# A change to a kernel

A Trainium2 kernel in raw Bass. Each change is traced through the code before it is run; then its result is given, and at the end why.

## The inputs

From the reference program:

~~~python
kernel_name = 'mk_adj_resnorm_d2_adj_512_e12ae5'
~~~

The reference program's inputs, by name, type and shape:

~~~text
x: float32 [4096, 512]
adj: float32 [4096, 4096]
L0_gnn_weight: float32 [512, 512]
L0_gnn_weight_u: float32 [4, 128, 1]
L0_gnn_weight_v: float32 [4, 128, 1]
L0_gnn_bias: float32 [1, 512]
L0_gnn_proj_w: float32 [512, 512]
L0_gnn_proj_b: float32 [512]
L1_gnn_weight: float32 [512, 512]
L1_gnn_bias: float32 [512]
L1_gnn_node_w: float32 [512, 1]
L1_gnn_edge_w: float32 [512, 512]
~~~

## The kernel

This version passes the check below. Parts that the changes do not touch are left out, as marked.

~~~python
import numpy as np
import concourse.bass as bass
from concourse import mybir
from contextlib import ExitStack
FP32 = mybir.dt.float32
F16 = mybir.dt.float16
BF16 = mybir.dt.bfloat16
U32 = mybir.dt.uint32
ALU = mybir.AluOpType
ACT = mybir.ActivationFunctionType
AX = mybir.AxisListType
RMAX = bass.bass_isa.ReduceOp.max
RADD = bass.bass_isa.ReduceOp.add
P = 128
N = 4096
D = 512
H = 4
DH = D // H
NT = N // P
KT = D // P
IC = 512
NIC = N // IC
IT = IC // P
XW = DH + 1
XP = DH + 2
NQ = NT // 4
EPS = 1e-5
SHIFT = 40.0
DEN = 1024.0
# ... lines 30 to 40 left out
def build(nc, x, adj, w0, wu, wv, b0, pw, pb, w1, b1, nw, ew, out):
    ctx = ExitStack()
    with ctx:
        def sem(name):
            return ctx.enter_context(nc.semaphore(name))
        y0_dram = nc.dram_tensor("y0_scratch", [N, D], FP32).ap()
        x1_dram = nc.dram_tensor("x1_scratch", [N, D], FP32).ap()
        f2_dram = nc.dram_tensor("f2_scratch", [H * NT, P], FP32).ap()
# ... lines 49 to 53 left out
        k.qm = keep("qm", [P, 2, H, NT], FP32, 4)
        k.score = keep("score", [P, NT], FP32, 4)
        k.small = keep("small", [P, 32], FP32, 4)
        k.at = keep.at
        k.bank = [ctx.enter_context(nc.psum_tensor(f"bank{i}", [P, 512], FP32)) for i in range(8)]
# ... lines 59 to 65 left out
def wait_apart(eng, done, value, passed):
    eng.wait_ge(done, value)
    eng.sem_inc(passed, 1)
def flat(ap):
    return ap.rearrange("p a n -> p (a n)")
X_BYTES = H * NT * 2 * 2 * XP * 2
def project0(nc, sem, k, x, w0, wu, wv, b0, pw, pb, y0_dram):
# ... lines 73 to 84 left out
    ident, bank = k.ident, k.bank
    w_in, c_in, id_done, bias_done = sem("p0_w_in"), sem("p0_c_in"), sem("p0_id_done"), sem("p0_bias_done")
    x_loaded = [sem(f"p0_x_loaded{i}") for i in range(4)]
    y_stored = [sem(f"p0_y_stored{i}") for i in range(4)]
    passed = [sem(f"p0_passed{i}") for i in range(3)]
    xb_done, xT_ps, xT_done, mm_s, mm_y = (sem("p0_" + n) for n in ("xb_done", "xT_ps", "xT_done", "mm_s", "mm_y"))
    s_done, y_done, prod_done, f_done = (sem("p0_" + n) for n in ("s_done", "y_done", "prod_done", "f_done"))
    x_t = x.rearrange("(t p) d -> p t d", p=P)
    y_t = y0_dram.rearrange("(t p) d -> p t d", p=P)
    with nc.Block() as block:
        @block.sync
        def _(sp):
# ... lines 97 to 104 left out
            with sp.Fori(1, NT // 4) as q:
                for u in range(4):
                    wait_apart(sp, y_done, q * 4 + u + 1, passed[0])
                    sp.dma_start(y_t[:, bass.ds(q * 4 + (u - 4), 1), :], y_sb[:, u:u + 1, :]).then_inc(y_stored[u], 16)
                    sp.dma_start(x_in[:, u:u + 1, :], x_t[:, bass.ds(q * 4 + u, 1), :]).then_inc(x_loaded[u], 16)
            for u in range(4):
                sp.wait_ge(y_done, NT + u + 1)
                sp.dma_start(y_t[:, NT - 4 + u, :], y_sb[:, u, :]).then_inc(y_stored[u], 16)
            for u in range(4):
                sp.wait_ge(y_stored[u], NT // 4 * 16)
        @block.gpsimd
        def _(pool):
# ... lines 117 to 121 left out
            nc.gpsimd.tensor_tensor(out=bias[:, 0, :], in0=bias[:, 0, :], in1=bias[:, 1, :],
                                    op=ALU.add).then_inc(bias_done, 1)
            pool.wait_ge(bias_done, 1)
# ... lines 125 to 130 left out
        def transpose_tile(pe, q, u):
            pe.wait_ge(x_loaded[u], q * 16 + 16)
            pe.wait_ge(xT_done, q * 4 + u + 1)
            for j in range(KT):
                last = nc.tensor.transpose(bank[u % 2][:, j * P:(j + 1) * P], x_in[:, u, j * P:(j + 1) * P], ident[:])
            last.then_inc(xT_ps, 1)
        def project_tile(pe, q, u):
            pe.wait_ge(xT_done, q * 4 + u + 3)
            pe.wait_ge(s_done, q * 4 + u + 1)
            for j in range(KT):
                last = nc.tensor.matmul(bank[2 + u % 2][:], xT[:, u % 2, j, :], w_sb[:, j, :],
                                        start=(j == 0), stop=(j == KT - 1))
            last.then_inc(mm_s, 1)
            pe.wait_ge(y_done, q * 4 + u + 3)
            for j in range(KT):
                last = nc.tensor.matmul(bank[4 + u % 2][:], xT[:, u % 2, j, :], p_sb[:, j, :],
                                        start=(j == 0), stop=(j == KT - 1))
            last.then_inc(mm_y, 1)
# ... lines 149 to 162 left out
        def _(act):
            act.sem_inc(xT_done, 2)
            act.sem_inc(s_done, 2)
            act.sem_inc(mm_y, 2)
            def copy_xT(q, u):
                act.wait_ge(xT_ps, q * 4 + u + 1)
                act.wait_ge(mm_y, q * 4 + u + 1)
                nc.scalar.activation(xT[:, u % 2, :, :].rearrange("p k n -> p (k n)"), bank[u % 2][:],
                                     ACT.Copy).then_inc(xT_done, 1)
            def copy_s(q, u):
                act.wait_ge(mm_s, q * 4 + u + 1)
                nc.scalar.activation(flat(k.sup[:, bass.ds(q * 4 + u, 1), :]), bank[2 + u % 2][:],
                                     ACT.Copy).then_inc(s_done, 1)
# ... lines 176 to 185 left out
        def _(dve):
            dve.sem_inc(y_done, 4)
            dve.wait_ge(c_in, 64)
            def tile(q, u, first):
                t = q * 4 + u
                dve.wait_ge(s_done, t + 3)
                st = flat(k.sup[:, bass.ds(t, 1), :]) if not isinstance(t, int) else k.sup[:, t, :]
                for i in range(2):
                    last = nc.vector.tensor_tensor(
                        out=prod[:, u % 2, i * H:(i + 1) * H, :].rearrange("p h d -> p (h d)"), in0=st,
                        in1=u_bc[:, i, :], op=ALU.mult)
                last.then_inc(prod_done, 1)
# ... lines 198 to 204 left out
                if not first:
                    dve.wait_ge(y_stored[u], q * 16)
# ... lines 207 to 214 left out
            nc.vector.tensor_reduce(out=k.small[:, 4:5], in_=smax[:], axis=AX.X, op=ALU.max).then_inc(f_done, 1)
            dve.wait_ge(f_done, 2 * NT + 1)
def power_of_two(link, out, peak, room):
    link(lambda v: v.tensor_scalar(out, peak, 1e-30, None, ALU.max))
    link(lambda v: v.reciprocal(out, out))
    link(lambda v: v.tensor_scalar(out, out, room, None, ALU.mult))
    link(lambda v: v.tensor_scalar(out.bitcast(U32), out.bitcast(U32), 0x7F800000, None, ALU.bitwise_and))
def linker(nc, dve, done):
    count = [0]
    def link(step):
        step(nc.vector).then_inc(done, 1)
        count[0] += 1
        dve.wait_ge(done, count[0])
    return link
def scale_support(nc, sem, k, f2_dram):
    k.xs = nc.alloc_sbuf_tensor_at("xs", [P, H, NT, 2, 2, XP], F16, offset=k.at)
    m = Map(nc, k.at + (X_BYTES + 31) // 32 * 32 + NT * D * 4)
    t1 = m("t1", [P, 2, 2, D], FP32, 4)
    arg = m("arg", [P, 2, H, NT], FP32, 4)
# ... lines 234 to 240 stand in the diff
        "local_done", "arg_done", "cs_done", "t1_dve", "t1_pool", "hi_done", "lo_done", "den_done"))
    def fac(mm, t):
        return arg[:, mm, :, bass.ds(t, 1)].broadcast_to([P, H, DH])
    def half(t, mm, part):
        return k.xs[:, :, bass.ds(t, 1), mm, part, 0:DH].rearrange("p h a d -> p (h a) d")
    def sup(t):
        return flat(k.sup[:, bass.ds(t, 1), :]).rearrange("p (h d) -> p h d", h=H)
    with nc.Block() as block:
        @block.tensor
        def _(pe):
            nc.tensor.transpose(bank[0][:, 0:P], f12[:, H:2 * H, :].rearrange("p h t -> p (h t)"),
# ... lines 252 to 258 left out
        def _(pool):
            pool.wait_ge(local_done, 1)
            nc.gpsimd.partition_all_reduce(gmax, peak, P, RMAX).then_inc(g_out, 1)
# ... lines 262 to 269 left out
        def _(act):
            act.wait_ge(f2_ps, 1)
            nc.scalar.activation(f2r, bank[0][:, 0:P], ACT.Copy).then_inc(f2_sb, 1)
# ... lines 273 to 279 left out
            with act.Fori(0, NT // 2) as i:
                for u in range(2):
                    t = i * 2 + u
                    for mm, ready in ((0, t1_dve), (1, t1_pool)):
                        act.wait_ge(ready, t + 1)
                        nc.scalar.activation(half(t, mm, 0), t1[:, u, mm, :].rearrange("p (h d) -> p h d", h=H),
                                             ACT.Copy).then_inc(hi_done, 1)
        @block.vector
        def _(dve):
            link = linker(nc, dve, steps)
            link(lambda v: v.tensor_reduce(out=peak[:, 0:4], in_=f12[:, 0:H, :], axis=AX.X, op=ALU.max))
            dve.sem_inc(local_done, 1)
            dve.sem_inc(lo_done, 4)
            dve.wait_ge(g_out, 1)
            for h in range(H):
                c = gmax[:, h:h + 1]
                nc.vector.tensor_scalar(arg[:, 0, h, :], f12[:, h, :], c, SHIFT, ALU.subtract, ALU.add)
                link(lambda v: v.tensor_scalar(arg[:, 1, h, :], f12[:, h, :], c, SLOPE, ALU.subtract, ALU.mult))
# ... lines 298 to 305 stand in the diff
            link(lambda v: v.tensor_copy(k.qm[:], qb))
            link(lambda v: v.tensor_scalar(arg[:], k.qm[:], 1e-37, None, ALU.max))
            link(lambda v: v.reciprocal(arg[:], arg[:]))
            link(lambda v: v.tensor_tensor(out=key, in0=key, in1=arg[:], op=ALU.mult))
            link(lambda v: v.tensor_scalar(k.qm[:, 1], k.qm[:, 1], -1.0, None, ALU.mult))
            for h in range(H):
                link(lambda v: v.tensor_scalar(arg[:, 0, h, :], f12[:, H + h, :], gmax[:, h:h + 1], 1.0 - SLOPE,
                                               ALU.add, ALU.mult))
            link(lambda v: v.tensor_scalar(arg[:, 1], arg[:, 0], -1.0, 0.0, ALU.mult, ALU.min))
            link(lambda v: v.tensor_scalar(arg[:, 0], arg[:, 0], 0.0, None, ALU.min))
            dve.sem_inc(arg_done, 1)
            dve.wait_ge(e_done, 2)
            link(lambda v: v.tensor_scalar(arg[:], key, DEN, None, ALU.mult))
# ... lines 319 to 323 left out
            dve.sem_inc(cs_done, 1)
            def scaled(t, u):
                dve.wait_ge(lo_done, t * 2 + 1)
                nc.vector.tensor_tensor(out=t1[:, u, 0, :].rearrange("p (h d) -> p h d", h=H), in0=sup(t),
                                        in1=fac(0, t), op=ALU.mult).then_inc(t1_dve, 1)
# ... lines 329 to 331 left out
                    nc.vector.tensor_tensor(out=half(t, mm, 1), in0=t1[:, u, mm, :].rearrange("p (h d) -> p h d", h=H),
                                            in1=half(t, mm, 0), op=ALU.subtract).then_inc(lo_done, 1)
            scaled(0, 0)
            with dve.Fori(0, NT // 2 - 1) as i:
                for u in range(2):
                    scaled(i * 2 + u + 1, (u + 1) % 2)
                    low(i * 2 + u, u)
            scaled(NT - 1, 1)
            low(NT - 2, 0)
            low(NT - 1, 1)
# ... lines 342 to 349 stand in the diff
    part = m("part", [P, IT, XW], FP32, 4)
    dinv = m("dinv", [P, IT], FP32, 4)
    stats = m("stats", [P, IT, 6], FP32, 4)
    mv = m("mv", [P, IT, 2], FP32, 4)
    rstd = m("rstd", [P, IT], FP32, 4)
# ... lines 355 to 372 stand in the diff
    f2_r = f2_dram.rearrange("(h c i) p -> h c (i p)", h=H, i=IT)
    with nc.Block() as block:
        @block.sync
        def _(sp):
# ... lines 377 to 390 stand in the diff
                             ).then_inc(s["y_stored"], 16)
                wait_apart(sp, s["y_stored"], c * 16 + 16, passed[0])
# ... lines 393 to 433 stand in the diff
                            begin = first and t4 == 0 and pt == 0 and i % 3 == 0
                            end = last_quad and t4 == 3 and pt == 1
                            op = nc.tensor.matmul(slot(h % 2, i), mask[:, t4, br, it * P:(it + 1) * P],
                                                  xs[:, h, bass.ds(q * 4 + t4, 1), br, pt, 0:XW].rearrange(
# ... lines 438 to 445 stand in the diff
                for h in range(H):
                    pe.wait_ge(s["acc_free"], c * H + h + 1)
                    t = tr if h == H - 1 else None
                    products(c, h, 0, first=True, tr=t)
                    with pe.Fori(1, NQ - 1) as q:
                        products(c, h, q, tr=t)
                    products(c, h, NQ - 1, last_quad=True, tr=t)
            with pe.Fori(0, NP // 2) as q:
                for u in range(2):
                    transpose_pair(pe, 0, q, u)
            chunk(0, 1)
# ... lines 457 to 476 stand in the diff
                        copy(tr, tr_q, u)
            def read_out(c, h, st):
                hh = c * H + h
                act.wait_ge(s["mask_free"], hh * NT + NT + 4)
                act.wait_ge(s["acc_free"], hh + 2)
                for i in range(IT):
                    last = nc.scalar.activation(part[:, i, :], slot(st, i), ACT.Copy,
                                                scale=k.expo[:, 2, h, bass.ds(c * IT + i, 1)])
                last.then_inc(s["part_done"], 1)
            def deviation(c):
                act.wait_ge(s["mv_done"], c * 2 + 2)
# ... lines 488 to 494 stand in the diff
                    else:
                        signs(c, h, 0)
                        if h:
                            read_out(c, h - 1, (h - 1) % 2)
                    signs(c, h, 1, tr if h == H - 1 else None, 0)
                    if h == 0 and prev is not None:
# ... lines 501 to 508 stand in the diff
            chunk(0, 1, None)
            with act.Fori(1, NIC - 1) as c:
                chunk(c, c + 1, c - 1)
            chunk(NIC - 1, None, NIC - 2)
            read_out(NIC - 1, H - 1, 1)
# ... lines 514 to 547 stand in the diff
                for i in range(IT):
                    nc.vector.scalar_tensor_tensor(
                        out=part[:, i, :], in0=slot(st, IT + i), scalar=k.expo[:, 3, h, bass.ds(c * IT + i, 1)],
# ... lines 551 to 562 stand in the diff
                    ys = y[:, i, h * DH:(h + 1) * DH]
                    last = nc.vector.scalar_tensor_tensor(out=ys, in0=part[:, i, 0:DH], scalar=dinv[:, i:i + 1],
                                                          in1=ys, op0=ALU.mult, op1=ALU.add)
                last.then_inc(s["acc_free"], 1)
            def moments(c):
                dve.wait_ge(s["acc_free"], c * H + H + 2)
                for i in range(IT):
                    last = nc.vector.bn_stats(stats[:, i, :], y[:, i, :])
                last.then_inc(s["stat_done"], 1)
                wait_apart(dve, s["stat_done"], c + 1, passed[2])
                for i in range(IT):
                    last = nc.vector.bn_aggr(mv[:, i, :], stats[:, i, :])
                last.then_inc(s["mv_done"], 1)
                dve.wait_ge(s["mv_done"], c * 2 + 1)
                nc.vector.tensor_scalar(mv[:, :, 1], mv[:, :, 1], EPS, None, ALU.add).then_inc(s["mv_done"], 1)
            def normalize(c):
                dve.wait_ge(s["std_done"], c + 1)
                nc.vector.reciprocal(rstd[:], rstd[:]).then_inc(s["inv_done"], 1)
                dve.wait_ge(s["inv_done"], c + 1)
                for i in range(IT):
# ... lines 583 to 610 stand in the diff
def project1(nc, sem, k, w1, nw, ew, x1_dram):
    m = Map(nc, k.at)
    k.hT = m("hT", [P, 2, KT, N], F16, 2)
    k.v = m("v", [P, 2, NT, D], F16, 2)
    k.free = m.at
    w_sb = m("w1_sb", [P, KT, D], FP32, 4)
    e_sb = m("e1_sb", [P, KT, D], FP32, 4)
    x_in = m("x1_in", [P, 2, IT, D], FP32, 4)
    xT = m("x1T", [P, 2, KT, IC], FP32, 4)
    n_bc = m("n_bc", [P, D], FP32, 4)
    prod = m("prod1", [P, IT, D], FP32, 4)
    assert m.at <= nc.sbuf_usable_end
    bank, ident, small = k.bank, k.ident, k.small
    peak, gmax = small[:, 12:14], small[:, 14:16]
    s_e, s_w, k.inv_e2, k.inv_w = small[:, 16:17], small[:, 17:18], small[:, 18:19], small[:, 19:20]
    steps, w_in, n_in, g_in, g_out, scale_done, xT_ps, xT_done, mm, hi, lo, prod_done, score_done, node_max, \
        node_exp, node_sum = (sem("p2_" + n) for n in (
            "steps", "w_in", "n_in", "g_in", "g_out", "scale_done", "xT_ps", "xT_done", "mm", "hi", "lo",
            "prod_done", "score_done", "node_max", "node_exp", "node_sum"))
    passed = [sem(f"p2_passed{i}") for i in range(3)]
    x_loaded = [sem(f"p2_x_loaded{i}") for i in range(2)]
    x1_r = x1_dram.rearrange("(c i p) d -> p c i d", i=IT, p=P)
    NJ = KT + IT
    with nc.Block() as block:
        @block.sync
        def _(sp):
            sp.dma_start(w_sb[:], w1.rearrange("(k p) d -> p k d", p=P)).then_inc(w_in, 16)
            sp.dma_start(e_sb[:], ew.rearrange("(k p) d -> p k d", p=P)).then_inc(w_in, 16)
            sp.dma_start(n_bc[:], nw.rearrange("d o -> (d o)").partition_broadcast(P)).then_inc(n_in, 16)
            with sp.Fori(0, NIC // 2) as c2:
                for u in range(2):
                    wait_apart(sp, score_done, c2 * 2 + u + 1, passed[0])
# ... lines 643 to 645 left out
        def _(pool):
            pool.wait_ge(g_in, 1)
            nc.gpsimd.partition_all_reduce(gmax, peak, P, RMAX).then_inc(g_out, 1)
            pool.wait_ge(node_max, 1)
            nc.gpsimd.partition_all_reduce(small[:, 21:22], small[:, 20:21], P, RMAX).then_inc(node_max, 1)
            pool.wait_ge(node_exp, 2)
            nc.gpsimd.partition_all_reduce(small[:, 24:25], small[:, 23:24], P, RADD).then_inc(node_sum, 1)
        @block.tensor
        def _(pe):
            def transposes(c2, u):
                c = c2 * 2 + u
                pe.wait_ge(x_loaded[u], c2 * 16 + 16)
                for j in range(KT):
                    pe.wait_ge(xT_done, c * KT + j + 1)
                    for i in range(IT):
                        last = nc.tensor.transpose(bank[j % 2][:, i * P:(i + 1) * P],
                                                   x_in[:, u, i, j * P:(j + 1) * P], ident[:])
                    last.then_inc(xT_ps, 1)
            def product(c2, u, j):
                c = c2 * 2 + u
                pe.wait_ge(lo, c * NJ + j + 1)
                for i in range(KT):
# ... lines 668 to 671 left out
                    last = nc.tensor.matmul(bank[2 + j % 4][:], left, right, start=(i == 0), stop=(i == KT - 1))
                last.then_inc(mm, 1)
            def chunk(c2, u, following):
                pe.wait_ge(xT_done, (c2 * 2 + u) * KT + KT + 2)
                for j in range(NJ):
                    product(c2, u, j)
                    if j == 3 and following is not None:
                        transposes(*following)
# ... lines 680 to 692 left out
        def _(act):
            act.sem_inc(xT_done, 2)
            def copies(c2, u):
                c = c2 * 2 + u
                for j in range(KT):
                    act.wait_ge(xT_ps, c * KT + j + 1)
                    nc.scalar.activation(xT[:, u, j, :], bank[j % 2][:], ACT.Copy).then_inc(xT_done, 1)
            def split(c2, u, following):
                for j in range(NJ):
                    act.wait_ge(mm, (c2 * 2 + u) * NJ + j + 1)
                    nc.scalar.activation(place(c2, u, j, 0), bank[2 + j % 4][:], ACT.Copy,
                                         scale=(s_e if j < KT else s_w)).then_inc(hi, 1)
# ... lines 705 to 714 left out
            nc.scalar.activation(k.score[:], k.score[:], ACT.Exp, bias=small[:, 22:23],
                                 accum_out=small[:, 23:24]).then_inc(node_exp, 2)
        @block.vector
        def _(dve):
            dve.sem_inc(lo, 4)
            dve.sem_inc(score_done, 2)
            link = linker(nc, dve, steps)
# ... lines 722 to 725 left out
            dve.sem_inc(g_in, 1)
# ... lines 727 to 730 left out
            dve.sem_inc(scale_done, 1)
            dve.wait_ge(n_in, 16)
            def chunk(c2, u):
                c = c2 * 2 + u
                dve.wait_ge(x_loaded[u], c2 * 16 + 16)
                for i in range(IT):
                    last = nc.vector.tensor_tensor(out=prod[:, i, :], in0=x_in[:, u, i, :], in1=n_bc[:], op=ALU.mult)
                last.then_inc(prod_done, 1)
                for j in range(NJ):
                    dve.wait_ge(hi, c * NJ + j + 1)
                    nc.vector.scalar_tensor_tensor(out=place(c2, u, j, 1), in0=bank[2 + j % 4][:],
                                                   scalar=(s_e if j < KT else s_w), in1=place(c2, u, j, 0),
                                                   op0=ALU.mult, op1=ALU.subtract).then_inc(lo, 1)
                    if j == 0:
                        dve.wait_ge(prod_done, c + 1)
                        nc.vector.tensor_reduce(out=k.score[:, bass.ds(c * IT, IT)], in_=prod[:], axis=AX.X,
                                                op=ALU.add).then_inc(score_done, 1)
# ... lines 748 to 750 left out
            dve.wait_ge(score_done, NIC + 2)
            link(lambda v: v.tensor_reduce(out=small[:, 20:21], in_=k.score[:], axis=AX.X, op=ALU.max))
            dve.sem_inc(node_max, 1)
            dve.wait_ge(node_max, 2)
            link(lambda v: v.tensor_scalar(small[:, 22:23], small[:, 21:22], -1.0, None, ALU.mult))
            dve.sem_inc(node_max, 1)
            dve.wait_ge(node_sum, 1)
            link(lambda v: v.reciprocal(small[:, 25:26], small[:, 24:25]))
            link(lambda v: v.tensor_scalar(k.score[:], k.score[:], small[:, 25:26], k.inv_w, ALU.mult, ALU.mult))
def attend1(nc, sem, k, adj, b1, x1_dram, out):
    m = Map(nc, k.free)
    pr = m("pr", [P, 2, N], FP32, 4)
    NM = 4
    QW = N // NM
    neg = m("neg", [P, NM, QW], FP32, 4)
    pT = m("pT", [P, 2, 2, IC], F16, 2)
    xr = m("xr", [P, 2, D], FP32, 4)
    bias = m("bias1", [P, D], FP32, 4)
    cmax = m("cmax", [P, 2, 8], FP32, 4)
    st = m("st1", [P, 2, 16], FP32, 4)
# ... lines 771 to 777 stand in the diff
    passed = [sem(f"a1_passed{i}") for i in range(3)]
# ... lines 779 to 784 stand in the diff
    with nc.Block() as block:
        @block.sync
        def _(sp):
# ... lines 788 to 794 stand in the diff
                        if not first:
                            wait_apart(sp, s["norm_done"], t + 1, passed[0])
                            sp.dma_start(out_r[:, bass.ds(t - 2, 1), :], xr[:, u:u + 1, :]).then_inc(o_out[u], 16)
                            wait_apart(sp, o_out[u], (t - u) * 8, passed[0])
                        sp.dma_start(xr[:, u:u + 1, :], x1_r[:, bass.ds(t, 1), :]).then_inc(x_in[u], 16)
            tile(0, 0, True)
            tile(1, 1, True)
            with sp.Fori(1, NT // 2) as i2:
                for u in range(2):
                    tile(i2 * 2 + u, u)
# ... lines 805 to 810 left out
        def _(pool):
            pool.wait_ge(s["b_in"], 16)
            with pool.Fori(0, NT // 2) as i2:
                for u in range(2):
                    t = i2 * 2 + u
                    for i in range(NM):
                        wait_apart(pool, neg_in[i], t * 16 + 16, passed[1])
                        nc.gpsimd.tensor_scalar(neg[:, i, :], neg[:, i, :], -1.0, BIG, ALU.add, ALU.mult
                                                ).then_inc(s["neg_done"], 1)
                    pool.wait_ge(x_in[u], i2 * 16 + 16)
                    nc.gpsimd.tensor_tensor(out=xr[:, u, :], in0=xr[:, u, :], in1=bias[:], op=ALU.add
                                            ).then_inc(s["x_biased"], 1)
# ... lines 823 to 829 stand in the diff
                        last = nc.tensor.matmul(bank[c % 4][:], hT[:, a, j, bass.ds(t * P, P)],
                                                hT[:, b, j, c * IC:(c + 1) * IC], start=(n == 0), stop=(n == 11))
                        n += 1
                last.then_inc(s["qk"], 1)
            def transposes(t, u, g):
                pe.wait_ge(s["exp_done"], t + 1)
                pe.wait_ge(s["lo"], t * NC + g + 1)
                for j in range(4):
                    last = nc.tensor.transpose(bank[4 + g % 2][:, j * P:(j + 1) * P],
                                               pr[:, u, (g * 4 + j) * P:(g * 4 + j + 1) * P], ident[:])
                last.then_inc(s["pT_ps"], 1)
            def values(t, u, g):
                pe.wait_ge(s["lo"], t * NC + g + 3)
                if g == 0:
                    pe.wait_ge(s["sum_done"], t + 1)
                for j in range(4):
                    for a, b in ((0, 0), (0, 1), (1, 0)):
                        last = nc.tensor.matmul(bank[6 + u][:], pT[:, g % 2, a, j * P:(j + 1) * P],
                                                v[:, b, g * 4 + j, :], start=(g == 0 and j == 0 and a == b),
                                                stop=(g == NC - 1 and j == 3 and a == 1))
                last.then_inc(s["pv"], 1)
# ... lines 851 to 871 left out
        def _(act):
            def exps(t, u):
                act.wait_ge(s["bias_done"], t + 1)
                nc.scalar.activation(pr[:, u, :], pr[:, u, :], ACT.Exp, bias=st[:, u, 1:2], scale=k.inv_e2,
                                     accum_out=st[:, u, 2:3]).then_inc(s["exp_done"], 1)
            def high(t, u, g):
                act.wait_ge(s["pT_ps"], t * NC + g + 1)
                act.wait_ge(s["pv"], t * NC + g + 1)
                nc.scalar.activation(pT[:, g % 2, 0, :], bank[4 + g % 2][:], ACT.Copy).then_inc(s["hi"], 1)
            def deviation(t, u):
                act.wait_ge(s["mv_done"], t * 2 + 2)
                nc.scalar.activation(st[:, u, 13:14], st[:, u, 12:13], ACT.Sqrt).then_inc(s["std_done"], 1)
            def step(t, u, prev=True):
                exps(t, u)
                if prev:
                    deviation(t - 1, 1 - u)
                for g in range(NC):
                    high(t, u, g)
            act.sem_inc(s["pv"], 2)
            step(0, 0, prev=False)
            with act.Fori(0, NT // 2 - 1) as i2:
                step(i2 * 2 + 1, 1)
                step(i2 * 2 + 2, 0)
            step(NT - 1, 1)
# ... lines 896 to 903 stand in the diff
            def mask_chunk(t, u, c):
                if c % 2 == 0:
                    dve.wait_ge(s["neg_done"], t * NM + c // 2 + 1)
                wait_apart(dve, s["qk"], t * NC + c + 1, passed[2])
                nc.vector.tensor_tensor_reduce(out=pr[:, u, c * IC:(c + 1) * IC], in0=bank[c % 4][:],
# ... lines 909 to 918 stand in the diff
                nc.vector.tensor_scalar(st[:, u, 3:4], st[:, u, 0:1], k.inv_e2, -1.0, ALU.mult, ALU.mult
                                        ).then_inc(s["max_done"], 1)
                dve.wait_ge(s["max_done"], t * 3 + 2)
                nc.vector.tensor_scalar(st[:, u, 1:2], st[:, u, 3:4], PSCALE, None, ALU.add
                                        ).then_inc(s["bias_done"], 1)
                nc.vector.tensor_scalar(st[:, u, 4:5], st[:, u, 0:1], -1.0e38, k.score[:, bass.ds(t, 1)],
                                        ALU.is_gt, ALU.mult).then_inc(s["max_done"], 1)
            def low(t, u, g):
                dve.wait_ge(s["hi"], t * NC + g + 1)
                nc.vector.tensor_tensor(out=pT[:, g % 2, 1, :], in0=bank[4 + g % 2][:], in1=pT[:, g % 2, 0, :],
                                        op=ALU.subtract).then_inc(s["lo"], 1)
            def coef(t, u):
                dve.wait_ge(s["exp_done"], t + 1)
                dve.wait_ge(s["max_done"], t * 3 + 3)
                nc.vector.reciprocal(st[:, u, 5:6], st[:, u, 2:3]).then_inc(s["coef_done"], 1)
                dve.wait_ge(s["coef_done"], t * 2 + 1)
                nc.vector.tensor_scalar(st[:, u, 5:6], st[:, u, 5:6], st[:, u, 4:5], None, ALU.mult
                                        ).then_inc(s["coef_done"], 1)
            def total(t, u):
                dve.wait_ge(s["pv"], t * NC + NC + 2)
                dve.wait_ge(s["coef_done"], t * 2 + 2)
                dve.wait_ge(s["x_biased"], t + 1)
                nc.vector.scalar_tensor_tensor(out=xr[:, u, :], in0=bank[6 + u][:], scalar=st[:, u, 5:6],
                                               in1=xr[:, u, :], op0=ALU.mult, op1=ALU.add).then_inc(s["sum_done"], 1)
                dve.wait_ge(s["sum_done"], t + 3)
                nc.vector.bn_stats(st[:, u, 6:12], xr[:, u, :]).then_inc(s["stat_done"], 1)
                wait_apart(dve, s["stat_done"], t + 1, passed[2])
                nc.vector.bn_aggr(st[:, u, 14:16], st[:, u, 6:12]).then_inc(s["mv_done"], 1)
                dve.wait_ge(s["mv_done"], t * 2 + 1)
                nc.vector.tensor_scalar(st[:, u, 12:13], st[:, u, 15:16], EPS, None, ALU.add
                                        ).then_inc(s["mv_done"], 1)
            def normalize(t, u):
                dve.wait_ge(s["std_done"], t + 1)
                nc.vector.reciprocal(st[:, u, 13:14], st[:, u, 13:14]).then_inc(s["inv_done"], 1)
                dve.wait_ge(s["inv_done"], t + 1)
                nc.vector.tensor_scalar(xr[:, u, :], xr[:, u, :], st[:, u, 14:15], st[:, u, 13:14],
                                        ALU.subtract, ALU.mult).then_inc(s["norm_done"], 1)
# ... lines 956 to 999 left out
~~~

## The check

Each version is built for the chip and then run in the instruction-level simulator with its race detector on. The run must end, and the outputs must be finite and agree with the reference within bounds. A version can fail by a data race, a semaphore race, a deadlock, NaN or inf, wrong values, a read of memory that it has not written, or a refusal by the build. The simulator fills memory that was never written with NaN and refuses most reads of bytes that still belong to an earlier tile. The race detector takes semaphore waits and drains, with what follows from them, as order. Queue order serves between TensorE's matmuls and transposes, except in the row-tile case below; on another engine it does not order a compute instruction's write after an earlier compute instruction's read, whatever the distance. It also counts as data races, when nothing orders them, two engines on one PSUM bank and 32-partition quadrant, reads included; two matmuls from different row tiles of one tiling mode into one bank and quadrant; and two Pool instructions in which different Q7 cores both read or both write the same 16 partitions, the cores being counted from each operand's start partition. A wait on an engine's compute instruction covers its earlier compute instructions. Most reads of SBUF or PSUM bytes last written under another tensor's name are refused, padding included.

## Change 1, to the kernel above

~~~diff
--- before.py
+++ after.py
@@ -234,7 +234,7 @@
     f2r = k.expo[:, 3].rearrange("p h t -> p (h t)")
     qb = k.expo[:, 2].rearrange("p h t -> p (h t)").bitcast(BF16).rearrange("p (a h t) -> p a h t", a=2, h=H)
     small, bank, ident, f12 = k.small, k.bank, k.ident, k.f12
-    peak, gmax, scale, kout = small[:, 0:5], small[:, 5:10], small[:, 10:11], small[:, 11:12]
+    peak, gmax, scale, ratio = small[:, 0:5], small[:, 5:10], small[:, 10:11], small[:, 11:12]
     steps, g_out, e_done, f2_ps, f2_sb, f2_out = (sem("p1_" + n) for n in
                                                   ("steps", "g_out", "e_done", "f2_ps", "f2_sb", "f2_out"))
     local_done, arg_done, cs_done, t1_dve, t1_pool, hi_done, lo_done, den_done = (sem("p1_" + n) for n in (
@@ -298,8 +298,7 @@
             link(lambda v: v.tensor_scalar(arg[:, 1], arg[:, 1], SHIFT, None, ALU.add))
             dve.sem_inc(arg_done, 1)
             power_of_two(link, scale, gmax[:, 4:5], 16384.0)
-            link(lambda v: v.reciprocal(kout, scale))
-            link(lambda v: v.tensor_scalar(kout, kout, DEN, None, ALU.mult))
+            link(lambda v: v.tensor_scalar(ratio, scale, 1.0 / DEN, None, ALU.mult))
             dve.wait_ge(e_done, 1)
             key = k.expo[:, 0:2]
             link(lambda v: v.tensor_copy(qb, key))
@@ -342,8 +341,9 @@
 def attend0(nc, sem, k, adj, y0_dram, f2_dram, x1_dram):
     m = Map(nc, k.at + (X_BYTES + 31) // 32 * 32)
     aT = m("aT", [P, NT, IC], BF16, 2)
-    f2b = m("f2b", [P, H, IC], FP32, 4)
+    f2b = m("f2b", [P, 2, IC], FP32, 4)
     sign = m("sign", [P, 2, 2, IC], BF16, 2)
+    signed = m("signed", [P, 2, 2, IC], BF16, 2)
     mask = m("mask", [P, 4, 2, IC], BF16, 2)
     stage = m("stage", [P, 2, IT, 2 * P], FP32, 4)
     y = m("y", [P, IT, D], FP32, 4)
@@ -355,18 +355,18 @@
     assert m.at <= nc.sbuf_usable_end
     bank, ident, xs = k.bank, k.ident, k.xs
     acc = [bank[0:3], bank[3:6]]
-    kout = k.small[:, 11:12]
+    ratio = k.small[:, 11:12]
     NP = NT // 2
     def slot(s, i):
         return acc[s][i // 3][:, i % 3 * XW:i % 3 * XW + XW]
-    names = ("sign_done", "sign_free", "mask_done", "mask_free", "acc_done", "part_done", "acc_free", "aT_ps0",
-             "aT_ps1", "aT_done0", "aT_done1", "stage_free", "f2_free", "y_loaded", "y_final", "y_stored",
-             "b_done", "sum_done", "den_done", "stat_done", "mv_done", "std_done", "inv_done")
+    names = ("sign_done", "edge_done", "mask_done", "mask_free", "acc_done", "part_done", "acc_free", "aT_ps",
+             "aT_done", "y_loaded", "y_final", "y_stored", "sum_done", "den_done", "stat_done", "mv_done",
+             "std_done", "inv_done")
     s = {n: sem("a0_" + n) for n in names}
     passed = [sem(f"a0_passed{i}") for i in range(3)]
     stage_in = [sem(f"a0_stage_in{i}") for i in range(2)]
-    f2_in = [sem(f"a0_f2_in{h}") for h in range(H)]
-    aT_ps, aT_done = [s["aT_ps0"], s["aT_ps1"]], [s["aT_done0"], s["aT_done1"]]
+    f2_in = [sem(f"a0_f2_in{h}") for h in range(2)]
+    SIGN0, EDGE0, MASK0, FREE0, APS0, AT0 = 17, 2, 3, 4, 3, 2
     adj_r = adj.rearrange("(c i p) n -> p c i n", i=IT, p=P)
     y0_r = y0_dram.rearrange("(c i p) d -> p c i d", i=IT, p=P)
     x1_r = x1_dram.rearrange("(c i p) d -> p c i d", i=IT, p=P)
@@ -377,14 +377,15 @@
             def load_adj(c):
                 with sp.Fori(0, NP // 2) as q:
                     for u in range(2):
-                        wait_apart(sp, s["stage_free"], c * NP + q * 2 + u + 1, passed[0])
+                        wait_apart(sp, s["aT_ps"], (c * NP + q * 2 + u) * 2 - 2 + APS0, passed[0])
                         sp.dma_start(stage[:, u, :, :],
                                      adj_r[:, bass.ds(c, 1), :, bass.ds(q * 512 + u * 256, 256)].rearrange(
                                          "p c i n -> p (c i) n")).then_inc(stage_in[u], 16)
             def load_f2(c, h):
-                wait_apart(sp, s["f2_free"], c * H + h + 1, passed[0])
-                sp.dma_start(f2b[:, h, :], f2_r[h, bass.ds(c, 1), :].rearrange("a n -> (a n)").partition_broadcast(P)
-                             ).then_inc(f2_in[h], 16)
+                wait_apart(sp, s["sign_done"], (c * H + h - 1) * NP + SIGN0, passed[0])
+                sp.dma_start(f2b[:, h % 2, :],
+                             f2_r[h, bass.ds(c, 1), :].rearrange("a n -> (a n)").partition_broadcast(P)
+                             ).then_inc(f2_in[h % 2], 16)
             def store_y(c):
                 wait_apart(sp, s["y_final"], c + 1, passed[0])
                 sp.dma_start(x1_r[:, bass.ds(c, 1), :, :].rearrange("p c i d -> p (c i) d"), y[:]
@@ -393,41 +394,41 @@
             def load_y(c):
                 sp.dma_start(y[:], y0_r[:, bass.ds(c, 1), :, :].rearrange("p c i d -> p (c i) d")
                              ).then_inc(s["y_loaded"], 16)
-            for h in range(H):
-                load_f2(0, h)
+            load_f2(0, 0)
             load_adj(0)
+            load_f2(0, 1)
             load_y(0)
-            for h in range(H - 1):
-                load_f2(1, h)
-            load_adj(1)
-            load_f2(1, H - 1)
+            def chunk(c):
+                load_f2(c, 2)
+                load_f2(c, 3)
+                load_f2(c + 1, 0)
+                load_adj(c + 1)
+                load_f2(c + 1, 1)
+            chunk(0)
             with sp.Fori(1, NIC - 1) as c:
                 store_y(c - 1)
                 load_y(c)
-                for h in range(H - 1):
-                    load_f2(c + 1, h)
-                load_adj(c + 1)
-                load_f2(c + 1, H - 1)
+                chunk(c)
+            load_f2(NIC - 1, 2)
+            load_f2(NIC - 1, 3)
             store_y(NIC - 2)
             load_y(NIC - 1)
             store_y(NIC - 1)
         def transpose_pair(pe, c, q, u):
             pe.wait_ge(stage_in[u], (c * (NP // 2) + q) * 16 + 16)
             for j in range(2):
-                pe.wait_ge(aT_done[j], c * NP + q * 2 + u + 1)
+                pe.wait_ge(s["aT_done"], c * NT + q * 4 + 2 * u + j - 1 + AT0)
                 for i in range(IT):
                     last = nc.tensor.transpose(bank[6 + j][:, i * P:(i + 1) * P],
                                                stage[:, u, i, j * P:(j + 1) * P], ident[:])
-                last.then_inc(aT_ps[j], 1)
-            pe.wait_ge(aT_ps[1], c * NP + q * 2 + u + 1)
-            pe.sem_inc(s["stage_free"], 1)
+                last.then_inc(s["aT_ps"], 1)
         @block.tensor
         def _(pe):
-            pe.sem_inc(s["stage_free"], 2)
+            pe.sem_inc(s["aT_ps"], APS0)
             def products(c, h, q, first=False, last_quad=False, tr=None):
                 hh = c * H + h
                 for t4 in range(4):
-                    pe.wait_ge(s["mask_done"], hh * NT + q * 4 + t4 + 1)
+                    pe.wait_ge(s["mask_done"], hh * NT + q * 4 + t4 + 1 + MASK0)
                     for i in range(2 * IT):
                         br, it = i // IT, i % IT
                         for pt in range(2):
@@ -438,8 +439,6 @@
                                                       "p a n -> p (a n)"),
                                                   start=begin, stop=end, skip_group_check=True)
                     op.then_inc(s["mask_free"], 1)
-                    if end:
-                        pass
                     if tr is not None and t4 % 2 == 1:
                         transpose_pair(pe, tr, q, t4 // 2)
             def chunk(c, tr):
@@ -457,20 +456,20 @@
             with pe.Fori(1, NIC - 1) as c:
                 chunk(c, c + 1)
             chunk(NIC - 1, None)
-        def copy_aT(eng, copy, c, q, u, j):
-            eng.wait_ge(aT_ps[j], c * NP + q * 2 + u + 1)
-            copy(flat(aT[:, bass.ds(q * 4 + 2 * u + j, 1), :]), bank[6 + j][:]).then_inc(aT_done[j], 1)
         @block.scalar
         def _(act):
-            act.sem_inc(s["f2_free"], 4)
-            act.sem_inc(aT_done[0], 1)
+            act.sem_inc(s["sign_done"], SIGN0)
+            act.sem_inc(s["aT_done"], AT0)
             def copy(c, q, u):
-                copy_aT(act, lambda o, i: nc.scalar.activation(o, i, ACT.Copy), c, q, u, 0)
+                for j in range(2):
+                    act.wait_ge(s["aT_ps"], c * NT + q * 4 + 2 * u + j + 1 + APS0)
+                    nc.scalar.activation(flat(aT[:, bass.ds(q * 4 + 2 * u + j, 1), :]), bank[6 + j][:],
+                                         ACT.Copy).then_inc(s["aT_done"], 1)
             def signs(c, h, q, tr=None, tr_q=None):
                 for u in range(2):
-                    act.wait_ge(s["sign_free"], (c * H + h) * NP + q * 2 + u + 1)
+                    act.wait_ge(s["edge_done"], (c * H + h) * NP + q * 2 + u - 1 + EDGE0)
                     for j in range(2):
-                        last = nc.scalar.activation(sign[:, u, j, :], f2b[:, h, :], ACT.Sign,
+                        last = nc.scalar.activation(sign[:, u, j, :], f2b[:, h % 2, :], ACT.Sign,
                                                     bias=k.f12[:, h, bass.ds(q * 4 + 2 * u + j, 1)])
                     last.then_inc(s["sign_done"], 1)
                     if tr is not None:
@@ -488,7 +487,7 @@
                 nc.scalar.activation(rstd[:], mv[:, :, 1], ACT.Sqrt).then_inc(s["std_done"], 1)
             def chunk(c, tr, prev):
                 for h in range(H):
-                    act.wait_ge(f2_in[h], c * 16 + 16)
+                    act.wait_ge(f2_in[h % 2], (c * 2 + h // 2) * 16 + 16)
                     if h == 0 and prev is not None:
                         signs(c, h, 0, c, NQ - 1)
                         read_out(prev, H - 1, 1)
@@ -501,8 +500,6 @@
                         deviation(prev)
                     with act.Fori(2, NQ) as q:
                         signs(c, h, q, tr if h == H - 1 else None, q - 1)
-                    act.wait_ge(s["sign_done"], (c * H + h) * NP + NP)
-                    act.sem_inc(s["f2_free"], 1)
             with act.Fori(0, NP // 2) as q:
                 for u in range(2):
                     copy(0, q, u)
@@ -514,34 +511,36 @@
             deviation(NIC - 1)
         @block.vector
         def _(dve):
-            dve.sem_inc(s["sign_free"], 2)
-            dve.sem_inc(s["mask_free"], 4)
+            dve.sem_inc(s["edge_done"], EDGE0)
+            dve.sem_inc(s["mask_done"], MASK0)
+            dve.sem_inc(s["mask_free"], FREE0)
             dve.sem_inc(s["acc_free"], 2)
-            dve.sem_inc(aT_done[1], 1)
-            def copy(c, q, u):
-                copy_aT(dve, nc.vector.tensor_copy, c, q, u, 1)
-            def masks(c, h, q, tr=None, tr_q=None):
-                hh = c * H + h
-                for u in range(2):
-                    if h == 0:
-                        for j in range(2):
-                            dve.wait_ge(aT_done[j], c * NP + q * 2 + u + 2)
-                    dve.wait_ge(s["sign_done"], hh * NP + q * 2 + u + 1)
-                    sg = sign[:, u, :, :].rearrange("p j n -> p (j n)")
-                    nc.vector.tensor_tensor(out=sg, in0=sg, in1=aT[:, bass.ds(q * 4 + 2 * u, 2), :].rearrange(
-                        "p j n -> p (j n)"), op=ALU.mult).then_inc(s["b_done"], 1)
-                    dve.wait_ge(s["b_done"], hh * NP + q * 2 + u + 1)
-                    for j in range(2):
-                        t4 = 2 * u + j
-                        dve.wait_ge(s["mask_free"], hh * NT + q * 4 + t4 + 1)
-                        for br, op in ((0, ALU.max), (1, ALU.min)):
-                            last = nc.vector.tensor_scalar(mask[:, t4, br, :], sign[:, u, j, :], 0.0,
-                                                           k.qm[:, br, h, bass.ds(q * 4 + t4, 1)], op, ALU.mult)
-                        last.then_inc(s["mask_done"], 1)
-                    dve.wait_ge(s["mask_done"], hh * NT + q * 4 + 2 * u + 2)
-                    dve.sem_inc(s["sign_free"], 1)
-                    if tr is not None:
-                        copy(tr, tr_q, u)
+            def edges(c, h, q, u):
+                pair = (c * H + h) * NP + q * 2 + u
+                if h == 0:
+                    dve.wait_ge(s["aT_done"], c * NT + q * 4 + 2 * u + 2 + AT0)
+                dve.wait_ge(s["mask_done"], pair * 2 - 2 + MASK0)
+                dve.wait_ge(s["sign_done"], pair + 1 + SIGN0)
+                nc.vector.tensor_tensor(out=signed[:, u, :, :].rearrange("p j n -> p (j n)"),
+                                        in0=sign[:, u, :, :].rearrange("p j n -> p (j n)"),
+                                        in1=aT[:, bass.ds(q * 4 + 2 * u, 2), :].rearrange("p j n -> p (j n)"),
+                                        op=ALU.mult).then_inc(s["edge_done"], 1)
+            def branches(c, h, q, u, j):
+                t4 = 2 * u + j
+                dve.wait_ge(s["mask_free"], (c * H + h) * NT + q * 4 + t4 - 3 + FREE0)
+                for br, op in ((0, ALU.max), (1, ALU.min)):
+                    last = nc.vector.tensor_scalar(mask[:, t4, br, :], signed[:, u, j, :], 0.0,
+                                                   k.qm[:, br, h, bass.ds(q * 4 + t4, 1)], op, ALU.mult)
+                last.then_inc(s["mask_done"], 1)
+            def masks(c, h, q, following):
+                for u in range(2):
+                    dve.wait_ge(s["edge_done"], (c * H + h) * NP + q * 2 + u + 1 + EDGE0)
+                    branches(c, h, q, u, 0)
+                    if u == 0:
+                        edges(c, h, q, 1)
+                    elif following is not None:
+                        edges(*following, 0)
+                    branches(c, h, q, u, 1)
             def read_out(c, h, st):
                 hh = c * H + h
                 dve.wait_ge(s["part_done"], hh + 1)
@@ -551,12 +550,11 @@
                         in1=part[:, i, :], op0=ALU.mult, op1=ALU.add).then_inc(s["sum_done"], 1)
                 dve.wait_ge(s["sum_done"], (hh + 1) * IT)
                 dve.wait_ge(s["acc_free"], hh + 2)
-                nc.vector.tensor_scalar(dinv[:], part[:, :, DH], 1e-30, None, ALU.max).then_inc(s["den_done"], 1)
-                dve.wait_ge(s["den_done"], hh * 3 + 1)
+                nc.vector.tensor_scalar(dinv[:], part[:, :, DH], 1e-30, ratio, ALU.max, ALU.mult
+                                        ).then_inc(s["den_done"], 1)
+                dve.wait_ge(s["den_done"], hh * 2 + 1)
                 nc.vector.reciprocal(dinv[:], dinv[:]).then_inc(s["den_done"], 1)
-                dve.wait_ge(s["den_done"], hh * 3 + 2)
-                nc.vector.tensor_scalar(dinv[:], dinv[:], kout, None, ALU.mult).then_inc(s["den_done"], 1)
-                dve.wait_ge(s["den_done"], hh * 3 + 3)
+                dve.wait_ge(s["den_done"], hh * 2 + 2)
                 if h == 0:
                     dve.wait_ge(s["y_loaded"], c * 16 + 16)
                 for i in range(IT):
@@ -583,28 +581,25 @@
                     last = nc.vector.tensor_scalar(y[:, i, :], y[:, i, :], mv[:, i, 0:1], rstd[:, i:i + 1],
                                                    ALU.subtract, ALU.mult)
                 last.then_inc(s["y_final"], 1)
-            def chunk(c, tr, prev):
+            def chunk(c, prev, last=False):
                 for h in range(H):
-                    if h == 0 and prev is not None:
-                        masks(c, h, 0, c, NQ - 1)
+                    masks(c, h, 0, (c, h, 1))
+                    if h:
+                        read_out(c, h - 1, (h - 1) % 2)
+                    elif prev is not None:
                         read_out(prev, H - 1, 1)
                         moments(prev)
-                    else:
-                        masks(c, h, 0)
-                        if h:
-                            read_out(c, h - 1, (h - 1) % 2)
-                    masks(c, h, 1, tr if h == H - 1 else None, 0)
+                    masks(c, h, 1, (c, h, 2))
                     if h == 0 and prev is not None:
                         normalize(prev)
-                    with dve.Fori(2, NQ) as q:
-                        masks(c, h, q, tr if h == H - 1 else None, q - 1)
-            with dve.Fori(0, NP // 2) as q:
-                for u in range(2):
-                    copy(0, q, u)
-            chunk(0, 1, None)
+                    with dve.Fori(2, NQ - 1) as q:
+                        masks(c, h, q, (c, h, q + 1))
+                    masks(c, h, NQ - 1, (c, h + 1, 0) if h < H - 1 else None if last else (c + 1, 0, 0))
+            edges(0, 0, 0, 0)
+            chunk(0, None)
             with dve.Fori(1, NIC - 1) as c:
-                chunk(c, c + 1, c - 1)
-            chunk(NIC - 1, None, NIC - 2)
+                chunk(c, c - 1)
+            chunk(NIC - 1, NIC - 2, last=True)
             read_out(NIC - 1, H - 1, 1)
             moments(NIC - 1)
             normalize(NIC - 1)
@@ -771,7 +766,7 @@
     assert m.at <= nc.sbuf_usable_end
     bank, ident, hT, v = k.bank, k.ident, k.hT, k.v
     NC = N // IC
-    names = ("neg_done", "neg_free", "qk", "s_done", "max_done", "bias_done", "exp_done", "coef_done",
+    names = ("neg_done", "qk", "s_done", "max_done", "bias_done", "exp_done", "coef_done",
              "pT_ps", "hi", "lo", "pv", "x_biased", "sum_done", "stat_done", "mv_done", "std_done", "inv_done",
              "norm_done", "b_in")
     s = {n: sem("a1_" + n) for n in names}
@@ -779,6 +774,7 @@
     neg_in = [sem(f"a1_neg_in{i}") for i in range(NM)]
     x_in = [sem(f"a1_x_in{i}") for i in range(2)]
     o_out = [sem(f"a1_o_out{i}") for i in range(2)]
+    S0 = 8
     adj_r = adj.rearrange("(t p) n -> p t n", p=P)
     x1_r = x1_dram.rearrange("(t p) d -> p t d", p=P)
     out_r = out.rearrange("(t p) d -> p t d", p=P)
@@ -788,7 +784,7 @@
             sp.dma_start(bias[:], b1.partition_broadcast(P)).then_inc(s["b_in"], 16)
             def tile(t, u, first=False):
                 for i in range(NM):
-                    wait_apart(sp, s["neg_free"], t * NM + i + 1, passed[0])
+                    wait_apart(sp, s["s_done"], (t - 1) * NC + 2 * i + 2 + S0, passed[0])
                     sp.dma_start(neg[:, i:i + 1, :], adj_r[:, bass.ds(t, 1), i * QW:(i + 1) * QW]
                                  ).then_inc(neg_in[i], 16)
                     if i == 1:
@@ -823,7 +819,7 @@
         @block.tensor
         def _(pe):
             def logits(t, c):
-                pe.wait_ge(s["s_done"], t * NC + c + 1)
+                pe.wait_ge(s["s_done"], t * NC + c - 3 + S0)
                 n = 0
                 for a, b in ((0, 0), (0, 1), (1, 0)):
                     for j in range(KT):
@@ -896,8 +892,7 @@
             deviation(NT - 1, 1)
         @block.vector
         def _(dve):
-            dve.sem_inc(s["s_done"], 4)
-            dve.sem_inc(s["neg_free"], 4)
+            dve.sem_inc(s["s_done"], S0)
             dve.sem_inc(s["lo"], 2)
             dve.sem_inc(s["norm_done"], 2)
             dve.sem_inc(s["sum_done"], 2)
@@ -909,10 +904,8 @@
                                                in1=neg[:, c // 2, c % 2 * IC:(c % 2 + 1) * IC], scale=1.0,
                                                scalar=-3.3e38, op0=ALU.add, op1=ALU.max,
                                                accum_out=cmax[:, u, c:c + 1]).then_inc(s["s_done"], 1)
-                if c % 2 == 1:
-                    dve.wait_ge(s["s_done"], t * NC + c + 5)
-                    dve.sem_inc(s["neg_free"], 1)
             def row_max(t, u):
+                dve.wait_ge(s["s_done"], t * NC + NC + S0)
                 nc.vector.tensor_reduce(out=st[:, u, 0:1], in_=cmax[:, u, :], axis=AX.X, op=ALU.max
                                         ).then_inc(s["max_done"], 1)
                 dve.wait_ge(s["max_done"], t * 3 + 1)
~~~

### Trace

1. Hunks in order.
 - scale_support names: `small[:, 11:12]` becomes `ratio`.
 - scale_support steps: `ratio = scale * 1/DEN` replaces the reciprocal pair.
 - attend0 maps: `f2b` shrinks from H to 2 slots; `signed` is added.
 - attend0 semaphores: `sign_free`, `stage_free`, `f2_free`, `b_done` and the split aT pairs go; `edge_done`, `aT_ps`, `aT_done` and the start constants come; `f2_in` has 2 members.
 - SP: `load_adj` and `load_f2` wait on other counters, and the load sequence is rewritten, tail included.
 - PE: `transpose_pair` and `products` waits.
 - ACT: does both bank 6 and 7 copies; `signs` waits on `edge_done`.
 - DVE: `edges`, `branches` and `masks` are pipelined; `read_out` has two `den_done` steps; `chunk` loses its copies.
 - attend1: `neg_free` goes, `S0 = 8`, and `row_max` gets a wait.

2. Does `ratio` keep the value? Before, dinv = (1/max)·DEN/scale. Now `tensor_scalar(dinv, part[:, :, DH], 1e-30, ratio, ALU.max, ALU.mult)` followed by the reciprocal gives 1/(max·scale/DEN). These are equal. The scalar is a [P,1] fp32 SBUF operand, written by a linked step in the earlier phase. `den_done` waits are hh*2+1 and hh*2+2, matching two increments per head.

3. Space: f2b was 4·512·4 = 8192 bytes and becomes 4096; `signed` is 2·2·512·2 = 4096. The net change is 0 bytes. `signed` is written by `edges` before `branches` reads it.

4. Are the stage slots and banks 6/7 protected? `load_adj` for pair p needs aT_ps ≥ 2p-2+3, so 2p-2 transposes are complete, that is, pairs through p-2, the previous user of slot u. For p=0 the wait is 1, met by the initial 3. `transpose_pair` for tile n needs aT_done ≥ n-1+2, so copies through n-2, the same bank, are finished. The ACT copy waits aT_ps ≥ n+1+3, so tile n is transposed. All three counters start on the engine that later increments them.

5. Can ACT overwrite aT while `edges` still reads it? `signs` for pair p waits `edge_done` ≥ p-1+2, so edges through p-2 are complete. The copy that follows at (q-1, u) is pair p-2. That is exactly enough, including `signs(c, h, 0, c, NQ - 1)` at the next chunk's start. The same wait covers overwriting `sign` slot u. In the other direction, `edges` at h=0 waits aT_done for both tiles of its pair.

6. `signed` and `mask`: `edges` for pair p waits mask_done ≥ 2p-2+3, so the branches of p-2 have read the slot. `branches` waits edge_done ≥ p+1+2, its own pair. For tile n it waits mask_free ≥ n-3+4, so products through n-4 have read that mask slot. `products` waits mask_done ≥ n+1+3. The first trip, last trip and the `following` handoffs at head ends keep the pair numbers continuous; no race shows here.

7. f2b slots: `load_f2(c,h)` waits sign_done ≥ (c·4+h-1)·16+17. For (0,2) this is 33 = 17+16, the signs of head 0, which was slot 0's last reader. For (1,0) it is 65, heads 0 to 2. `f2_in[h % 2]` at (c·2 + h//2)·16+16 counts two loads per chunk per slot. The data is protected. The cost is that SP now stalls until a given head's signs are finished, so the order of SP's program matters.

8. SP order in a middle trip, c=1: `store_y(0)`, `load_y(1)`, then `load_f2(1,2)`. `store_y(0)` needs `normalize(0)`, reached by DVE in chunk 1 head 0, which needs only f2 (1,0), already loaded. `load_y(1)` is then issued before any wait on head 1's signs. In chunk 0 too, `load_y(0)` precedes `chunk(0)`. `load_adj(c+1)` waits only for transposes PE performs in head 3, whose f2 is already issued. These trips advance.

9. SP tail, where the order differs:
`load_f2(NIC - 1, 2)`, `load_f2(NIC - 1, 3)`, `store_y(NIC - 2)`, `load_y(NIC - 1)`.
`load_f2(7,2)` waits (30-1)·16+17 = 481, the signs of head (7,0): reachable. `load_f2(7,3)` waits (31-1)·16+17 = 497 = 17+480, so all 16 sign pairs of heads through hh=29, which is (7,1), must be complete. Only afterwards does SP reach `load_y(7)`.

10. Can ACT finish the signs of (7,1) without `load_y(7)`? DVE in chunk 7, h=1, runs `masks(c, 1, 0, (c, 1, 1))`, doing edges for pairs 0, 1 and 2 of hh=29, and then `read_out(c, 0, 0)`. There `if h == 0: dve.wait_ge(s["y_loaded"], c * 16 + 16)` demands 128. Loads 0 to 6 give 7·16 = 112; the eighth is `load_y(7)`. DVE stops there, before `masks(c, 1, 1, ...)`.

11. ACT for pair p of hh=29 needs edges through p-2. With pairs 0 to 2 edged it can at most finish pair 4 out of 0 to 15. So sign_done stays at or below 17+464+5 = 486, short of 497. SP waits on ACT, ACT on DVE's edges, DVE on SP's `load_y(7)`. Nothing else increments `y_loaded` or `sign_done`. The cycle closes on every schedule.

12. attend1: `load` of neg chunk i at tile t waits s_done ≥ (t-1)·8+2i+2+8, so both mask chunks reading that slot are finished. `logits` for n waits n-3+8, so bank c%4's reader n-4 is complete. `row_max` waits t·8+8+8, covering all eight `cmax` columns. These are consistent.

13. Weighing: the buffer reuse counts hold in every changed counter, and no race, illegal operand or unwritten read was found. The tail order in SP gives a certain three-engine wait cycle in the last chunk of attend0, before attend1 runs. The forecast is a hang.

Verdict before the run: it deadlocks (chance of passing: 3 in 100).

### Result

The version deadlocked.

~~~text
DeadlockException: Deadlock detected!
simulate(): machine quiescent with 9 timeline(s) still parked — deadlock:
  Core 0: ACT waits for DVE, DVE waits for SP, SP waits for ACT.
  The program has branches, so an instruction said to be still to come may never run.
  Core 0: ACT is stuck at I-13186 (FusedRegOps, just before kernel.py:472): a0_edge_done (Sem139) is 469 and must be >= 470. DVE I-9122 (TensorTensor, kernel.py:524) would add 1, but comes 8 instructions after I-9112, where DVE is stuck; 20 more instructions would add to it.
  Core 0: DVE is stuck at I-9112 (TensorScalarPtr, kernel.py:562): a0_y_loaded (Sem147) is 112 and must be >= 128. SP I-1212 (DMACopy, kernel.py:395) would add 16, but comes 5 instructions after I-1205, where SP is stuck.
  Core 0: SP is stuck at I-1205 (EventSemaphore, just before kernel.py:386): a0_sign_done (Sem138) is 486 and must be >= 497. ACT I-6543 (Activation, kernel.py:472) adds 1 on each pass of its loop, and ACT is stuck in that loop at I-13186; 13 more instructions would add to it.
  Core 0: PE is stuck at I-13044 (FusedRegOps, just before kernel.py:437): a0_mask_done (Sem140) is 935 and must be >= 936. DVE I-9119 (TensorScalarPtr, kernel.py:532) would add 1, but comes 6 instructions after I-9112, where DVE is stuck; 43 more 
~~~

## Trying a fix

Steps 9 to 11 found it. SP stands at `a0_sign_done` 486 against 497, ACT at `a0_edge_done` 469 against 470, DVE at `a0_y_loaded` 112 against 128. PE's 935 against 936 follows; its cut line changes nothing. The repair must issue `load_y(NIC - 1)` before both tail f2 loads.

~~~diff
--- before.py
+++ after.py
@@ -410,8 +410,8 @@
                 load_y(c)
                 chunk(c)
+            store_y(NIC - 2)
+            load_y(NIC - 1)
             load_f2(NIC - 1, 2)
             load_f2(NIC - 1, 3)
-            store_y(NIC - 2)
-            load_y(NIC - 1)
             store_y(NIC - 1)
         def transpose_pair(pe, c, q, u):
~~~

`store_y(NIC - 2)` needs only `normalize(6)`, reached in head (7,0), whose f2 is already issued, as is that of (7,1). `load_y(7)` then frees `read_out(7, 0)`, and the waits for 481 and 497 can be met. No count or byte changes, and the tail now follows the middle trips. The remaining risk is a fault in attend1, which the failing run never reached; its printed `s_done` counts agree. Chance of passing: 92 in 100.

The patched version passed the check.

The passing run confirms that the new order lets attend0 end and that attend1, which the failing run never reached, is clean in the simulator; the patched version was not run on a chip. The patch cures the fault and keeps the two-slot `f2b`. The try's "before both tail f2 loads" is too strong: `load_f2(NIC - 1, 2)` waits for 481, which is reachable without `load_y(NIC - 1)`, so only the second load had to follow. No other printed place needs mending.

## Why change 1 failed

Each engine's stream runs in program order, and a wait needs its increment: a load that a consumer needs must not stand behind a wait for progress that the consumer can make only after that load. Before the change, chunk 7's f2 rows went into four slots in the last loop trip, so no f2 load stood in the tail. Engines synchronize only through semaphores, so a chip would hang as well.

The trace in hindsight. The forecast of a hang was right, and steps 9 to 11 decided it. Two details are off without changing the outcome. In step 10, `masks(c, 1, 0, (c, 1, 1))` does the edges of pairs 1 and 2 only; pair 0's were done as `following` in head 0's last `masks` call, so the total of three holds. Step 4 speaks of three counters, but its waits use two, `aT_ps` and `aT_done`. Step 8's claim that the middle trips advance is supported by the hang sitting in chunk 7, and the patched version keeps those trips. The attend1 counts of step 12 lie after the hang; the failing run did not reach them, and the patched version passes with those lines unchanged.

To carry over. When a buffer gets fewer slots, its loads wait on later consumer progress than before, so recheck the queue order of every other load on that engine, in the peeled tail as well as the loop: a load must not sit behind a wait that can be met only after that load. A wait on the same consumer that can be met without the load, such as the one in `store_y(NIC - 2)`, may stand before it.
